# A change to a kernel

A Trainium2 kernel in raw Bass. Each change is traced through the code before it is run; then its result is given, and at the end why.

## The inputs

From the reference program:

~~~python
kernel_name = 'mk_seq_preln_d2_jaxref_r8_7bec94'
~~~

The reference program's inputs, by name, type and shape:

~~~text
L0_attn_hidden_states: float32 [2, 512, 256]
L0_attn_k_cache: float32 [2, 512, 16, 16]
L0_attn_v_cache: float32 [2, 512, 16, 16]
L0_attn_cos: float32 [2, 512, 16]
L0_attn_sin: float32 [2, 512, 16]
L0_attn_Wq: float32 [256, 256]
L0_attn_Wk: float32 [256, 256]
L0_attn_Wv: float32 [256, 256]
L0_attn_Wo: float32 [256, 256]
L0_attn_Wg: float32 [256, 256]
L0_attn_Wb: float32 [256, 16]
L0_attn_conv_wq: float32 [256, 4]
L0_attn_conv_wk: float32 [256, 4]
L0_attn_conv_wv: float32 [256, 4]
L0_attn_norm_w: float32 [16]
L0_ffn_gate_w: float32 [8, 256]
L0_ffn_expert_fc1: float32 [8, 176, 256]
L0_ffn_expert_fc2: float32 [8, 176, 256]
L0_ffn_expert_proj: float32 [8, 256, 176]
L0_ffn_shared_fc1: float32 [704, 256]
L0_ffn_shared_fc2: float32 [704, 256]
L0_ffn_shared_proj: float32 [256, 704]
L0_ffn_shared_gate_w: float32 [1, 256]
L1_attn_Wqkv: float32 [256, 2560]
L1_attn_Wo: float32 [2048, 256]
L1_ffn_gate_w: float32 [16, 256]
L1_ffn_w_gate: float32 [16, 176, 256]
L1_ffn_w_up: float32 [16, 176, 256]
L1_ffn_w_down: float32 [16, 256, 176]
~~~

## The kernel

This version passes the check below. Parts that the changes do not touch are left out, as marked.

~~~python
from contextlib import ExitStack
import numpy as np
import concourse.bass as bass
from concourse import mybir
P = 128
BATCH, SEQ, DIM = 2, 512, 256
TOK = BATCH * SEQ
NT = TOK // P
KD = DIM // P
HALF = TOK // 2
EPS = 1e-5
H0, D0, CONV = 16, 16, 4
CH = 16
# ... lines 14 to 18 left out
SCALE = 0.08838834764831845
SOFTCAP = 30.0
# ... lines 21 to 30 left out
WE = 2 * KD * MOE[0][2] + 2 * DIM
# ... lines 32 to 40 left out
        self.sem, self.n = sem, 0
# ... lines 42 to 44 left out
def build(nc, io):
    ctx = ExitStack()
    with ctx:
        def sb(name, shape, dt=F32):
            return ctx.enter_context(nc.sbuf_tensor(name, shape, dt))
        def sem(name):
            return ctx.enter_context(nc.semaphore(name))
        bank = [ctx.enter_context(nc.psum_tensor(f"bank{i}", [P, 512], F32)) for i in range(8)]
        x_sb = sb("x_sb", [P, NT, DIM])
        xn = sb("xn", [P, NT, DIM])
        xnT = sb("xnT", [P, KD, TOK])
        ident = sb("ident", [P, P])
        causal_t = sb("causal_t", [P, P])
        headmask = sb("headmask", [P, P])
        stats = sb("stats", [P, NT, 6])
        mv = sb("mv", [P, NT, 2])
        std = sb("std", [P, NT])
        rstd = sb("rstd", [P, NT])
        eps_ln = sb("eps_ln", [P, 1])
        warm = sb("warm", [P, 10])
        rw = [sb(f"rw{s}", [P, KD, MOE_GATES[s]]) for s in range(2)]
        tri = [sb(f"tri{s}", [P, MOE[s][0] ** 2]) for s in range(2)]
        w0 = sb("w0", [P, 5, KD, DIM])
        wo0 = sb("wo0", [P, KD, DIM])
        conv_w = sb("conv_w", [P, 3, KD, CONV])
# ... lines 70 to 73 left out
        s_wk = Signal(sem("s_wk"))
        s_wr = Signal(sem("s_wr"))
        s_cst = Signal(sem("s_cst"))
# ... lines 77 to 81 left out
        n_const = 16 * len(consts)
        ln_st, ln_mv, ln_rs = (Signal(sem(f"ln_{n}")) for n in ("st", "mv", "rs"))
        ln_std, ln_xn, ln_tp, ln_xT = (sem(f"ln_{n}") for n in ("std", "xn", "tp", "xT"))
        class Norm:
            def dve(self, dve, arrived):
                for half in range(2):
                    tiles = range(half * 4, half * 4 + 4)
                    for n in tiles:
                        if n % 2 == 0:
                            dve.wait_ge(arrived[n // 2].sem, 16)
                        ln_st.by(nc.vector.bn_stats(stats[:, n, :], x_sb[:, n, :]))
# ... lines 93 to 99 stand in the diff
                    dve.wait_ge(ln_rs.sem, half + 1)
# ... lines 101 to 119 stand in the diff
                    mm.then_inc(ln_tp, 1)
        norm = Norm()
        rest = make_rest(nc, io, sem, sb, arena, bank, dict(
            x_sb=x_sb, xn=xn, xnT=xnT, ident=ident, causal_t=causal_t, stats=stats, mv=mv, std=std, rstd=rstd,
            eps_ln=eps_ln, warm=warm, rw=rw, tri=tri, w0=w0, s_xres=s_xres, s_const=s_const, n_const=n_const,
            ln_st=ln_st, ln_mv=ln_mv, ln_rs=ln_rs, ln_std=ln_std, ln_xn=ln_xn, ln_tp=ln_tp, ln_xT=ln_xT))
# ... lines 126 to 132 stand in the diff
            for j in range(2):
                sp.dma_start(x_sb[:, 2 * j:2 * j + 2, :], io["x"][:, 2 * j:2 * j + 2, :]).then_inc(s_x[j].sem, 16)
# ... lines 135 to 145 stand in the diff
            rest.sp(sp, attn0)
        @block.gpsimd
        def _(pool):
            pool.memset(eps_ln[:], EPS).then_inc(s_eps, 1)
            pool.memset(warm[:, 0:2], 0.0).then_inc(s_eps, 1)
            attn0.pool(pool)
            rest.pool(pool)
        @block.scalar
# ... lines 154 to 166 stand in the diff
        def _(dve):
            norm.dve(dve, s_x)
            attn0.dve(dve)
            rest.dve(dve, attn0)
def make_rest(nc, io, sem, sb, arena, bank, g):
    warm, spare = g["warm"], iter(range(2, 10))
    x_sb, xn, xnT, ident, causal_t, stats, mv, std, rstd, eps_ln, rw, tri, w0 = (
        g[n] for n in ("x_sb", "xn", "xnT", "ident", "causal_t", "stats", "mv", "std", "rstd", "eps_ln", "rw", "tri", "w0"))
    s_xres, s_const, n_const = g["s_xres"], g["s_const"], g["n_const"]
    ln_st, ln_mv, ln_rs, ln_std, ln_xn, ln_tp, ln_xT = (
        g[n] for n in ("ln_st", "ln_mv", "ln_rs", "ln_std", "ln_xn", "ln_tp", "ln_xT"))
    def at(off, n):
        assert off + n <= ARENA
        return arena[:, off:off + n]
# ... lines 181 to 199 left out
    FE, HB = MOE[0][2], MOE[0][2] // 2
# ... lines 201 to 203 left out
    bs = at(15632, 2 * FE).rearrange("p (r n) -> p r n", r=2)
# ... lines 205 to 246 left out
    IT, LAST = [], []
# ... lines 248 to 251 left out
        for half in range(2):
# ... lines 253 to 279 left out
    LN = [(t, 4 + t) for t in range(4)] + 2 * [(0, 1), (2, 3), (4, 5), (6, 7)]
    LN_RES = [1, 2, 3, 4, 5, 6, 7, 8, 10, 10, 12, 12]
    LN_OLD = [0, 0, 0, 0, 2, 4, 2, 4, 5, 6, 7, 8]
    LN_BANK = [bank[7], bank[7], bank[6], bank[6], bank[2], bank[3], bank[2], bank[2], bank[2], bank[2], bank[6], bank[7]]
# ... lines 284 to 309 left out
    s_pl, s_pf, s_tab, s_zf, s_rows, s_we = (sem(f"ds_{n}") for n in ("pl", "pf", "tab", "zf", "rows", "we"))
# ... lines 311 to 318 left out
    cw_dram = nc.dram_tensor("cw_rows", (4, 16, HALF), F32, kind="Internal").ap()
    class Rest:
# ... lines 321 to 328 left out
        def ln_std(self, act, e):
            sl = 2 * (e % 4)
            act.wait_ge(ln_mv.sem, NT + 2 * e + 2)
            nc.scalar.activation(std[:, sl:sl + 2], mv[:, sl:sl + 2, 1], ACT.Sqrt, bias=eps_ln[:]).then_inc(ln_std, 1)
        def ln_norm(self, dve, e):
            sl = 2 * (e % 4)
            dve.wait_ge(ln_std, 2 + e + 1)
# ... lines 336 to 339 left out
            for i, n in enumerate(LN[e]):
                nc.vector.tensor_scalar(xn[:, n, :], x_sb[:, n, :], mv[:, sl + i, 0:1], rstd[:, sl + i:sl + i + 1],
                                        ALU.subtract, ALU.mult).then_inc(ln_xn, 1)
        def ln_turn(self, pe, e):
            pe.wait_ge(ln_xn, NT + 2 * e + 2)
# ... lines 345 to 349 left out
        def ln_evac(self, act, e):
            act.wait_ge(ln_tp, 4 + e + 1)
            if e < 4:
                v6 = xnT[:].rearrange("p k (g b u x) -> p k g b u x", g=2, b=BATCH, u=2)
                dst = v6[:, :, e // 2, :, e % 2, :]
                src = LN_BANK[e][:].rearrange("p (k b x) -> p k b x", k=KD, b=BATCH)
# ... lines 356 to 621 left out
        def sp(self, sp, attn0):
# ... lines 623 to 678 left out
            for M in range(F1, F1END):
                L = M - F1 + NL0
# ... lines 681 to 1095 left out
        def rotate(self, dve, name, src, dst):
# ... lines 1097 to 1099 left out
            nc.vector.tensor_tensor(rt[0:hd, :], src[hd:P, :], sinT[hd:P, :], ALU.mult).then_inc(s_rot, 1)
            nc.vector.tensor_tensor(rt[hd:P, :], src[0:hd, :], sinT[0:hd, :], ALU.mult).then_inc(s_rot, 1)
            nc.vector.tensor_tensor(ru, src[:], cosT, ALU.mult).then_inc(s_rot, 1)
            dve.wait_ge(s_rot, 3 * r + 3)
            nc.vector.tensor_tensor(dst, rt, ru, ALU.add).then_inc(s_qr, 1)
# ... lines 1105 to 1110 left out
        def dve(self, dve, attn0):
            dve.wait_ge(s_const.sem, n_const)
# ... lines 1113 to 1172 left out
            for n in range(NH):
# ... lines 1174 to 1190 left out
                for pair in range(2):
                    dve.wait_ge(s_pv, n * 2 + 1 + pair)
                    o = b_o[pair][:, 0:2 * (DH + 1)].rearrange("p (t d) -> p t d", t=2)
                    nc.vector.reciprocal(rc[:, 2 * pair:2 * pair + 2], o[:, :, DH]).then_inc(s_rc, 1)
# ... lines 1195 to 1252 left out
def make_attn0(nc, io, sem, sb, arena, bank, rest, g):
    xnT, xn, ident, headmask, w0, wo0, conv_w, norm_w = (
        g[n] for n in ("xnT", "xn", "ident", "headmask", "w0", "wo0", "conv_w", "norm_w"))
    x_sb, s_xres, s_wk, s_wr, s_cst, s_const, n_const, ln_xT = (
        g[n] for n in ("x_sb", "s_xres", "s_wk", "s_wr", "s_cst", "s_const", "n_const", "ln_xT"))
    def at(off, n):
        assert off + n <= ARENA
        return arena[:, off:off + n]
    rt = at(0, 4096).rearrange("p (n h x) -> p n h x", n=NT, h=H0)
    qc = at(4096, 2048).rearrange("p (a t) -> p a t", a=KD)
    kq = at(6144, 4096).rearrange("p (u n) -> p u n", u=8)
    XYW = 2 * 2112
    xyf = at(10240, 2 * XYW)
    XO = 10240 + 2 * XYW
    comp = at(XO, 4096).rearrange("p (y j u) -> p y j u", y=2, j=CH)
    kc = at(XO + 4096, 2048).rearrange("p (a t) -> p a t", a=KD)
    vc = at(XO + 6144, 2048).rearrange("p (a t) -> p a t", a=KD)
    ftc = at(XO + 4096, 4096).rearrange("p (u y r) -> p u y r", u=P, y=2)
    NP = KD * BATCH * (SEQ + CONV - 1)
    PADW = SEQ + CONV - 1
# ... lines 1273 to 1279 stand in the diff
    w0f = w0[:].rearrange("p t k n -> p (t k n)")
    tmp = [w0f[:, 0:512], w0f[:, 512:1024]]
    qpre = at(0, 2048).rearrange("p (a t) -> p a t", a=KD)
    qx = at(XO, 4096).rearrange("p (q t) -> p q t", q=4)
    ub = [w0f[:, 1536 + 512 * s:2048 + 512 * s].rearrange("p (q n) -> p q n", q=4) for s in range(2)]
    ubf = w0f[:, 1536:2560]
    gate = xn
    sh = sb("sh", [P, 4, P])
# ... lines 1288 to 1295 stand in the diff
    warm = g["warm"]
    wn = sb("wn", [P, P])
    wz = sb("wz", [P, P])
    qn = sb("qn", [P, P])
    wul = sb("wul", [P, P])
    FO = XO + 14372
# ... lines 1302 to 1305 left out
    eps_l2c = 1e-6
    hmc = lambda h: headmask[:, h * D0:h * D0 + 1]
    hm8 = headmask[:].rearrange("p (h x) -> p h x", x=D0)[:, :, 0]
    s_pz = sem("a0_pz")
    s_pp = sem("a0_pp")
    s_pe = sem("a0_pe")
    s_cv = sem("a0_cv")
    s_cvv = sem("a0_cvv")
    s_sik = sem("a0_sik")
    s_siq = sem("a0_siq")
    s_siv = sem("a0_siv")
    s_sqk = sem("a0_sqk")
    s_sqq = sem("a0_sqq")
    s_b = sem("a0_b")
    s_bs = sem("a0_bs")
    s_ssk = sem("a0_ssk")
    s_ssq = sem("a0_ssq")
    s_w = sem("a0_w")
# ... lines 1324 to 1366 left out
    s_ftt = sem("a0_ftt")
    s_fte = sem("a0_fte")
    s_fo = sem("a0_fo")
# ... lines 1370 to 1376 stand in the diff
    uo = [[bank[0], bank[1]], [bank[2], bank[3]]]
    sacc = [bank[4], bank[5]]
    b_xy, b_fin = bank[6], bank[7]
# ... lines 1380 to 1411 left out
    class Attn0:
# ... lines 1413 to 1415 left out
        def sp(self, sp):
            sp.wait_ge(s_qz, 1)
            sp.wait_ge(s_siq, KD)
            for q in range(4):
                for j in range(4):
# ... lines 1421 to 1443 stand in the diff
                        mm = nc.tensor.matmul(bank[0][:, n * H0:(n + 1) * H0], xnT[:, k, n * P:(n + 1) * P],
                                              w0[:, B_, k, ::D0], start=(k == 0), stop=(k == KD - 1),
                                              skip_group_check=True)
                mm.then_inc(s_b, 1)
            def sums(src, ready, dst, done):
                for a in range(KD):
                    pe.wait_ge(ready, a + 1)
                    for n in range(NT):
                        mm = nc.tensor.matmul(dst[:, n * H0 + a * 8:n * H0 + a * 8 + 8], src[:, a, n * P:(n + 1) * P],
                                              hm8, start=True, stop=True, skip_group_check=True)
                mm.then_inc(done, 1)
            def grams(a, t):
                e = a * 4 + t
# ... lines 1457 to 1475 stand in the diff
                    m = 4 * i + j
# ... lines 1477 to 1494 stand in the diff
                if i == 0:
                    pe.wait_ge(s_cmp, 16)
                if i == 4:
# ... lines 1498 to 1500 left out
                for j in range(4):
                    mm = nc.tensor.transpose(bank[4 + i % 4][:, j * P:(j + 1) * P], comp[:, y, j0 + j, :], ident[:])
# ... lines 1503 to 1549 left out
            def units(i, parts=(0, 1)):
                t, b, hh = fi_of(i)
                n = b * 4 + t
                if 0 in parts:
                    if i == 0:
                        pe.wait_ge(s_el, el_n + 2)
                        pe.wait_ge(s_fta, 8)
# ... lines 1557 to 1563 stand in the diff
                    pe.wait_ge(s_sdd, i + 1)
                    pe.wait_ge(s_sdp, i + 1)
                for hq in parts:
# ... lines 1567 to 1579 left out
            for c in range(NCH):
# ... lines 1581 to 1620 left out
                if c == 27:
                    pe.wait_ge(ln_xT, 4 + 1)
# ... lines 1623 to 1627 left out
        def fin_turn(self, pe, t):
            pe.wait_ge(s_fy, 2 * t + 2)
            if t:
                pe.wait_ge(s_xres.sem, t)
                if t > 1:
                    pe.wait_ge(ln_xT, 4 + 2)
# ... lines 1634 to 1636 left out
        def fin_out(self, pe, t, batches=(0, 1)):
# ... lines 1638 to 1640 left out
            for b in batches:
                for k in range(KD):
                    mm = nc.tensor.matmul(b_fin[:, b * DIM:(b + 1) * DIM], fyt[:, (b * 2 + k) * P:(b * 2 + k + 1) * P],
                                          wo0[:, k, :], start=(k == 0), stop=(k == KD - 1), skip_group_check=True)
            if 1 in batches:
# ... lines 1646 to 1680 stand in the diff
                        qpre[:, a, :].rearrange("p (n u v x) -> p n v u x", n=NT, v=2, u=2)[:, :, :, u, :],
# ... lines 1682 to 1720 stand in the diff
            for i in range(4):
                act.wait_ge(s_ut, 5 + i)
                if i == 0:
                    act.wait_ge(s_pz, 6)
                for jj in range(4):
                    j = 4 * i + jj
                    nc.scalar.copy(ful[1][:, j:CH, :, j].rearrange("p r c -> p c r"),
                                         bank[4 + i][:, jj * P:(jj + 1) * P].rearrange("p (c r) -> p c r", c=8)[:, :, j:CH])
                nc.scalar.copy(pul[:, 4 * i:4 * i + 4].rearrange("p j c i -> p (j c i)"), bank[4 + i][:]).then_inc(s_uz, 1)
            for i in range(4):
                act.wait_ge(s_vt, i + 1)
                nc.scalar.copy(rt[:, 2 * i:2 * i + 2, :, D0:32].rearrange("p n h d -> p (n h) d"),
                               bank[i][:].rearrange("p (m d) -> p m d", d=D0)).then_inc(s_siv, 1)
            for u in range(8):
                act.wait_ge(s_kqm, u + 1)
                nc.scalar.copy(kq[:, u, :], bank[6 + u % 2][:]).then_inc(s_kqe, 1)
            for i in range(4):
                act.wait_ge(s_g, i + 1)
                nc.scalar.activation(gate[:, 2 * i:2 * i + 2, :].rearrange("p n c -> p (n c)"), bank[4 + i % 2][:],
                                     ACT.Sigmoid).then_inc(s_ge, 1)
            for i in range(8):
                y, r0, n = i % 2, i // 2 * 4, 2 if i == 7 else 4
                act.wait_ge(s_ft, i + 1)
                nc.scalar.copy(ftc[:, :, y, r0:r0 + n].rearrange("p u r -> p r u"),
                               b_ft[i % 3][:, 0:n * P].rearrange("p (r u) -> p r u", r=n)).then_inc(s_fta, 1)
            def spread(i):
                t, b, hh = fi_of(i)
                u0 = (b * 4 + t) * 16 + hh * 8
# ... lines 1749 to 1755 stand in the diff
                src = ftc[:, u0:u0 + 8, :, :].rearrange("p u y r -> p (u y) r")
                for c in spread_of(i)[1]:
                    ins = nc.scalar.activation(ftbd[i % 3].rearrange("p h y c r -> p (h y) c r")[:, :, place_c(c), :], src,
                                               ACT.Copy, scale=hmc(c))
                ins.then_inc(s_sda, 1)
            def xye(i):
# ... lines 1762 to 1767 left out
                nc.scalar.copy(xy_x(i), xy_from(i, 0)).then_inc(s_xya, 1)
# ... lines 1769 to 1774 left out
            for c in range(NCH):
                t, c8, par, u, s = c // 8, c % 8, c % 2, c // 4, c // 2 % 2
                if c < NCH - 1:
                    for h in range(2):
# ... lines 1779 to 1783 left out
                        rows = slice(s * 32, s * 32 + 32)
                        src = uo[h][s][rows, 0:256].rearrange("p (j b n) -> p j b n", j=2, b=2)[:, :, 0, :]
                        dst = ub[s][rows, 2 * h:2 * h + 2, 0:64]
# ... lines 1787 to 1819 left out
        def act_std(self, act, t):
            act.wait_ge(s_fss, 2 * t + 2)
            nc.scalar.activation(fst[1], fst[0], ACT.Sqrt).then_inc(s_fsd, 1)
        def act_turn(self, act, t):
            act.wait_ge(s_ftt, t + 1)
            nc.scalar.copy(fyt, b_fin[:]).then_inc(s_fte, 1)
        def pool(self, pool):
            for t in range(3):
                pool.memset(pad[t][:, :, :, 0:CONV - 1], 0.0).then_inc(s_pz, 1)
# ... lines 1829 to 1831 left out
            pool.wait_ge(s_cst.sem, g["n_cst"])
            pool.wait_ge(g["s_id"].sem, 16)
            nc.gpsimd.tensor_copy(place[:, :, 0:D0], ident[:].rearrange("p (h d) -> p h d", d=D0)).then_inc(s_one, 1)
            for e in range(8):
                a, t = e // 4, e % 4
# ... lines 1837 to 1848 stand in the diff
            pool.wait_ge(s_pz, 6)
            for r in range(CH):
                ins = pool.memset(ful[0][:, r, :, r:r + 1], 1.0)
            ins.then_inc(s_pz, 1)
            pool.wait_ge(s_const.sem, n_const)
# ... lines 1854 to 1856 left out
            pool.memset(at(XO, 4096), 0.0).then_inc(s_qz, 1)
# ... lines 1858 to 1860 left out
            for h in range(4):
                rows = slice(32 * h, 32 * h + 32)
# ... lines 1863 to 1870 left out
            nc.gpsimd.tensor_tensor(wz[:], kn[:], beta[:], ALU.mult).then_inc(s_srk, 1)
            pool.wait_ge(s_srk, 2)
            pool.wait_ge(s_b, 1)
# ... lines 1874 to 1876 left out
            def spread(i):
                t, b, hh = fi_of(i)
                u0 = (b * 4 + t) * 16 + hh * 8
# ... lines 1880 to 1886 stand in the diff
                src = ftc[:, u0:u0 + 8, :, :].rearrange("p u y r -> p (u y) r")
                for c in spread_of(i)[2]:
                    ins = nc.gpsimd.tensor_scalar(ftbd[i % 3].rearrange("p h y c r -> p (h y) c r")[:, :, place_c(c), :], src,
                                                  hmc(c), 1.0, ALU.mult, ALU.mult)
# ... lines 1891 to 1898 left out
            def finish_y(t):
# ... lines 1900 to 1902 left out
                nc.gpsimd.tensor_tensor(fsq.rearrange("p (n d) -> p n d", d=D0), ov,
                                        fst[2].unsqueeze(2).to_broadcast([P, 32, D0]), ALU.mult).then_inc(s_fy, 1)
# ... lines 1905 to 1921 left out
                if i in (12, 15):
                    finish_y((i - 12) // 3)
            for t in range(2, 4):
# ... lines 1925 to 1967 stand in the diff
                nc.vector.tensor_tensor(rt[:, n0:n0 + 2, :, 0:D0].rearrange("p n h d -> p (n h) d"),
# ... lines 1969 to 1998 stand in the diff
                    dve.wait_ge(s_wul, 1)
                nc.vector.tensor_tensor(aul[:, 4 * i:4 * i + 4].rearrange("p j c i -> p j (c i)"),
                                        bank[4 + i][:].rearrange("p (j n) -> p j n", j=4),
# ... lines 2002 to 2004 left out
            for m in range(CH + 2):
# ... lines 2006 to 2022 left out
                if i < CH - 1:
                    dve.wait_ge(s_el, el_t[m] - (1 if z >= 1 else 0) - 0 - (0 if z >= 1 else 1))
                    dst = ful[0][:, i + 1:CH, :, 0:w]
                    nc.vector.tensor_tensor(dst, dst, tt, ALU.subtract).then_inc(s_el, 1)
                if z >= 1:
                    dve.wait_ge(s_el, el_z[z] - 1 - (1 if i < CH - 1 else 0))
                    dst = ful[1][:, z:CH, :, 0:z]
                    nc.vector.tensor_tensor(dst, dst, tz, ALU.add).then_inc(s_el, 1)
            dve.wait_ge(s_siv, KD + 4)
            dve.wait_ge(s_srk, 2)
            for n in (0, 4):
                nc.vector.tensor_tensor(rt[:, n, :, D0:32], rt[:, n, :, D0:32],
                                        wz[:, n * H0:(n + 1) * H0].unsqueeze(2).to_broadcast([P, H0, D0]), ALU.mult).then_inc(s_el, 1)
# ... lines 2036 to 2038 left out
            def spread(i):
                t, b, hh = fi_of(i)
                u0 = (b * 4 + t) * 16 + hh * 8
                if i == 0:
# ... lines 2043 to 2049 stand in the diff
                for c in spread_of(i)[0]:
                    ins = nc.vector.tensor_scalar(ftbd[i % 3].rearrange("p h y c r -> p (h y) c r")[:, :, place_c(c), :], src,
                                                  hmc(c), None, ALU.mult)
# ... lines 2053 to 2068 left out
            nc.vector.tensor_scalar(qn[:], bank[6][:, 0:P], eps_l2c, 16e-5, ALU.add, ALU.mult).then_inc(s_w, 1)
# ... lines 2070 to 2075 left out
            for c in range(NCH):
                t, c8, par, u, s = c // 8, c % 8, c % 2, c // 4, c // 2 % 2
                if c < NCH - 1:
                    for h in range(2):
# ... lines 2080 to 2084 left out
                        rows = slice(64 + s * 32, 64 + s * 32 + 32)
                        src = uo[h][s][rows, 0:256].rearrange("p (j b n) -> p j b n", j=2, b=2)[:, :, 1, :]
                        dst = ub[s][rows, 2 * h:2 * h + 2, 64:P]
# ... lines 2088 to 2092 left out
                    for h in range(2):
                        dve.wait_ge(s_su[h], c + 1)
                        dst = sh[:, 2 * h:2 * h + 2, :].rearrange("p q (b n) -> p (q b) n", b=2)
# ... lines 2096 to 2116 left out
        def fin_ss(self, dve, t):
            dve.wait_ge(s_fsq, t + 1)
            nc.vector.tensor_reduce(fst[2], fsq.rearrange("p (n d) -> p n d", d=D0), AX.X, ALU.add).then_inc(s_fss, 1)
            dve.wait_ge(s_fss, 2 * t + 1)
            nc.vector.scalar_tensor_tensor(out=fst[0].rearrange("p (b h) -> p b h", b=2),
                                           in0=fst[2].rearrange("p (b h) -> p b h", b=2), scalar=1.0 / D0,
                                           in1=qn[:].rearrange("p (b t h) -> p b t h", b=2, t=4)[:, :, t, :],
                                           op0=ALU.mult, op1=ALU.add).then_inc(s_fss, 1)
        def fin_ri(self, dve, t):
            dve.wait_ge(s_fsd, t + 1)
            nc.vector.reciprocal(fst[2], fst[1]).then_inc(s_fri, 1)
# ... lines 2128 to 2132 left out
def layouts(inp):
    f = lambda n: np.asarray(inp[n])
    out = {}
    def tiles_of_rows(w):
        pad = -w.shape[0] % P
# ... lines 2138 to 2190 left out
def kernel(**inputs):
# ... lines 2192 to 2195 left out
    io = {n: nc.dram_tensor(f"in_{n}", a.shape, mybir.dt.from_np(a.dtype), kind="ExternalInput").ap()
          for n, a in arrays.items()}
    io["out"] = nc.dram_tensor("out_x", (P, NT, DIM), F32, kind="ExternalOutput").ap()
# ... lines 2199 to 2202 left out
~~~

## The check

Each version is built for the chip and then run in the instruction-level simulator with its race detector on. The run must end, and the outputs must be finite and agree with the reference within bounds. A version can fail by a data race, a semaphore race, a deadlock, NaN or inf, wrong values, a read of memory that it has not written, or a refusal by the build. The simulator fills memory that was never written with NaN and refuses most reads of bytes that still belong to an earlier tile. The race detector takes semaphore waits and drains, with what follows from them, as order. Queue order serves between TensorE's matmuls and transposes, except in the row-tile case below; on another engine it does not order a compute instruction's write after an earlier compute instruction's read, whatever the distance. It also counts as data races, when nothing orders them, two engines on one PSUM bank and 32-partition quadrant, reads included; two matmuls from different row tiles of one tiling mode into one bank and quadrant; and two Pool instructions in which different Q7 cores both read or both write the same 16 partitions, the cores being counted from each operand's start partition. A wait on an engine's compute instruction covers its earlier compute instructions. Most reads of SBUF or PSUM bytes last written under another tensor's name are refused, padding included.

## Change 1, to the kernel above

~~~diff
--- before.py
+++ after.py
@@ -93,7 +93,6 @@
                     for n in tiles:
                         dve.wait_ge(ln_st.sem, n + 1)
                         ln_mv.by(nc.vector.bn_aggr(mv[:, n, :], stats[:, n, :]))
-                for half in range(2):
                     tiles = slice(half * 4, half * 4 + 4)
                     dve.wait_ge(ln_std, half + 1)
                     ln_rs.by(nc.vector.reciprocal(rstd[:, tiles], std[:, tiles]))
@@ -101,19 +100,19 @@
                     for n in range(half * 4, half * 4 + 4):
                         nc.vector.tensor_scalar(xn[:, n, :], x_sb[:, n, :], mv[:, n, 0:1], rstd[:, n:n + 1],
                                                 ALU.subtract, ALU.mult).then_inc(ln_xn, 1)
-            def act(self, act):
-                for half in range(2):
-                    tiles = slice(half * 4, half * 4 + 4)
-                    act.wait_ge(ln_mv.sem, 4 * half + 4)
-                    nc.scalar.activation(std[:, tiles], mv[:, tiles, 1], ACT.Sqrt, bias=eps_ln[:]).then_inc(ln_std, 1)
-                for q in range(2 * KD):
-                    half, k = q // KD, q % KD
+            def act_std(self, act, half):
+                tiles = slice(half * 4, half * 4 + 4)
+                act.wait_ge(ln_mv.sem, 4 * half + 4)
+                nc.scalar.activation(std[:, tiles], mv[:, tiles, 1], ACT.Sqrt, bias=eps_ln[:]).then_inc(ln_std, 1)
+            def act_turn(self, act, half):
+                for k in range(KD):
+                    q = half * KD + k
                     act.wait_ge(ln_tp, q + 1)
                     nc.scalar.copy(xnT[:, k, half * HALF:(half + 1) * HALF], bank[q][:]).then_inc(ln_xT, 1)
-            def pe(self, pe):
-                for q in range(2 * KD):
-                    half, k = q // KD, q % KD
-                    pe.wait_ge(ln_xn, 4 * (half + 1))
+            def pe_turn(self, pe, half):
+                pe.wait_ge(ln_xn, 4 * (half + 1))
+                for k in range(KD):
+                    q = half * KD + k
                     for j in range(4):
                         mm = nc.tensor.transpose(bank[q][:, j * P:(j + 1) * P],
                                                  xn[:, half * 4 + j, k * P:(k + 1) * P], ident[:])
@@ -126,7 +125,7 @@
         attn0 = make_attn0(nc, io, sem, sb, arena, bank, rest, dict(
             warm=warm, xnT=xnT, xn=xn, ident=ident, headmask=headmask, w0=w0, wo0=wo0, conv_w=conv_w, norm_w=norm_w,
             x_sb=x_sb, s_xres=s_xres, s_wk=s_wk, s_wr=s_wr, s_cst=s_cst, n_cst=32, s_id=s_id, s_const=s_const,
-            n_const=n_const, ln_xT=ln_xT))
+            n_const=n_const, ln_xT=ln_xT, norm=norm))
         block = ctx.enter_context(nc.Block())
         @block.sync
         def _(sp):
@@ -135,11 +134,11 @@
             sp.dma_start(ident[:], io["ident"]).then_inc(s_id.sem, 16)
             for j in range(2, 4):
                 sp.dma_start(x_sb[:, 2 * j:2 * j + 2, :], io["x"][:, 2 * j:2 * j + 2, :]).then_inc(s_x[j].sem, 16)
-            sp.dma_start(w0[:, 0], io["w0"][:, 0]).then_inc(s_wk.sem, 16)
+            sp.dma_start(w0[:, 0:2], io["w0"][:, 0:2]).then_inc(s_wk.sem, 16)
             sp.dma_start(headmask[:], io["headmask"]).then_inc(s_cst.sem, 16)
             sp.dma_start(conv_w[:], io["conv_w"]).then_inc(s_cst.sem, 16)
             sp.wait_ge(s_id.sem, 16)
-            sp.dma_start(w0[:, 1:5], io["w0"][:, 1:5]).then_inc(s_wr.sem, 16)
+            sp.dma_start(w0[:, 2:5], io["w0"][:, 2:5]).then_inc(s_wr.sem, 16)
             for dst, name in consts:
                 sp.dma_start(dst[:], io[name]).then_inc(s_const.sem, 16)
             attn0.sp(sp)
@@ -154,13 +153,15 @@
         def _(act):
             act.wait_ge(s_eps, 2)
             nc.scalar.activation(warm[:, 1:2], warm[:, 0:1], ACT.Sqrt)
-            norm.act(act)
+            norm.act_std(act, 0)
+            norm.act_turn(act, 0)
+            norm.act_std(act, 1)
             attn0.act(act)
             rest.act(act, attn0)
         @block.tensor
         def _(pe):
             pe.wait_ge(s_id.sem, 16)
-            norm.pe(pe)
+            norm.pe_turn(pe, 0)
             attn0.pe(pe)
             rest.pe(pe, attn0)
         @block.vector
@@ -1273,7 +1274,7 @@
     pad = [at(XO + 8192 + NP * t, NP).rearrange("p (a b t) -> p a b t", a=KD, b=BATCH) for t in range(3)]
     sq = [at(XO + 8192 + NP * t, 2048).rearrange("p (a t) -> p a t", a=KD) for t in range(2)]
     ftbd = [at(XO + 8192 + 2048 * s, 2048).rearrange("p (h y c r) -> p h y c r", h=8, y=2, c=8) for s in range(3)]
-    kbd = [at(XO + 14372 + 2048 * s, 2048).rearrange("p (b c h j) -> p b c h j", b=BATCH, c=8, h=8) for s in range(3)]
+    kbd = [at(XO + 14372 + 2048 * s, 1024).rearrange("p (b c h j) -> p b c h j", b=BATCH, c=8, h=4) for s in range(3)]
     aul = at(XO + 14372, 2048).rearrange("p (j c i) -> p j c i", j=CH, c=8)
     pul = at(XO + 8192, 2048).rearrange("p (j c i) -> p j c i", j=CH, c=8)
     ful = [at(XO + 14372 + 2048 * (1 + y), 2048).rearrange("p (r c j) -> p r c j", r=CH, c=8) for y in range(2)]
@@ -1288,8 +1289,9 @@
     hdiag = sb("hdiag", [P, 4, D0])
     seed = w0f[:, 1024:1280]
     place = sb("place", [P, 8, 32])
-    cmpt = [w0f[:, 256 * r:256 * (r + 1)].rearrange("p (y n) -> p y n", y=2) for r in range(2)]
+    cmpt = [w0f[:, 256 * r:256 * (r + 1)].rearrange("p (b n) -> p b n", b=BATCH) for r in range(2)]
     evod = sb("evod", [P, 2])
+    hm4 = sb("hm4", [P, 4])
     beta = sb("beta", [P, P])
     kn = sb("kn", [P, P])
     rkn = w0f[:, 1280:1408]
@@ -1370,7 +1372,11 @@
     s_one = sem("a0_one")
     K_, Q_, V_, B_, G_ = range(5)
     NFI = 16
-    KBP, KBA = range(0, 4), range(4, 8)
+    KBP, KBA = range(0, 2), range(2, 4)
+    PROJ = [(0, 0, 0), (1, 0, 0), (0, 0, 1), (1, 0, 1), (0, 1, 0), (0, 1, 1), (1, 1, 0), (1, 1, 1),
+            (2, 0, 0), (2, 0, 1), (2, 1, 0), (2, 1, 1)]
+    def proj_bank(q):
+        return bank[4 + q % 4] if q < 8 else bank[1 + q % 2]
     def spread_of(i):
         a, b = (3, 6) if i < 4 else (1, 4)
         return range(0, a), range(a, b), range(b, 8)
@@ -1421,23 +1427,23 @@
                     o = q % 2 * 64 + j * D0
                     sp.dma_start(qx[32 * j:32 * j + D0, q, :], qc[o:o + D0, q // 2, :]).then_inc(s_qx, 16)
         def pe(self, pe):
-            q = 0
-            for t in range(3):
-                for b in range(BATCH):
-                    if t == 0:
-                        pe.wait_ge(ln_xT, KD * (b + 1))
-                        if b == 0:
-                            pe.wait_ge(s_wk.sem, 16)
-                    if t == 1 and b == 0:
-                        pe.wait_ge(s_wr.sem, 16)
-                    for a in range(KD):
-                        if q >= 4:
-                            pe.wait_ge(s_pe, q - 3)
-                        for k in range(KD):
-                            mm = nc.tensor.matmul(bank[4 + q % 4][:], w0[:, t, k, a * P:(a + 1) * P],
-                                                  xnT[:, k, b * SEQ:(b + 1) * SEQ], start=(k == 0), stop=(k == KD - 1))
-                        mm.then_inc(s_pp, 1)
-                        q += 1
+            def proj(q):
+                t, a, b = PROJ[q]
+                if q == 0:
+                    pe.wait_ge(ln_xT, KD)
+                    pe.wait_ge(s_wk.sem, 16)
+                if q == 2:
+                    pe.wait_ge(ln_xT, 2 * KD)
+                if q == 8:
+                    pe.wait_ge(s_wr.sem, 16)
+                if q in (4, 5, 6, 7):
+                    pe.wait_ge(s_pe, q - 3)
+                if q in (10, 11):
+                    pe.wait_ge(s_pe, q - 1)
+                for k in range(KD):
+                    mm = nc.tensor.matmul(proj_bank(q)[:], w0[:, t, k, a * P:(a + 1) * P],
+                                          xnT[:, k, b * SEQ:(b + 1) * SEQ], start=(k == 0), stop=(k == KD - 1))
+                mm.then_inc(s_pp, 1)
             def betas():
                 for n in range(NT):
                     for k in range(KD):
@@ -1457,19 +1463,21 @@
                 pe.wait_ge(s_kba, e + 1)
                 pe.wait_ge(s_kbp, e + 1)
                 pe.wait_ge(s_siq, a + 1)
-                for b in range(BATCH):
-                    gi = e * 2 + b
+                for g4 in range(2):
+                    gi, rows = e * 2 + g4, slice(64 * g4, 64 * g4 + 64)
                     if gi >= 4:
                         pe.wait_ge(s_cmp, gi - 3)
-                    elif gi == 0:
-                        pe.wait_ge(s_pe, 12)
-                    for y, src in enumerate((kc, qc)):
-                        for r in range(4):
-                            o = b * SEQ + t * P + (r if y == 0 else r % 2 * 2 + r // 2) * 32
-                            mm = nc.tensor.matmul(bank[4 + gi % 4][r * 32:(r + 1) * 32, y * 256:(y + 1) * 256],
-                                                  src[:, a, o:o + 32],
-                                                  kbd[e % 3][:, b, 2 * r:2 * r + 2, :, :].rearrange("p c h j -> p (c h j)"),
-                                                  start=True, stop=True, skip_group_check=True)
+                    else:
+                        pe.wait_ge(s_pe, gi + 5)
+                    for b in range(BATCH):
+                        for y, src in enumerate((kc, qc)):
+                            for r in range(4):
+                                o = b * SEQ + t * P + (r if y == 0 else r % 2 * 2 + r // 2) * 32
+                                dst = bank[4 + gi % 4][r * 32:(r + 1) * 32, b * 256:(b + 1) * 256]
+                                mm = nc.tensor.matmul(dst.rearrange("p (m y j) -> p m y j", m=8, y=2)[:, :, y, :],
+                                                      src[rows, a, o:o + 32],
+                                                      kbd[e % 3][rows, b, 2 * r:2 * r + 2, :, :].rearrange("p c h j -> p (c h) j"),
+                                                      start=True, stop=True, skip_group_check=True)
                     mm.then_inc(s_gr, 1)
             def turn_k(i):
                 for j in range(4):
@@ -1477,18 +1485,29 @@
                     n, a = m // 2, m % 2
                     mm = nc.tensor.transpose(bank[1 + i % 2][:, j * P:(j + 1) * P], kc[:, a, n * P:(n + 1) * P], ident[:])
                 mm.then_inc(s_kt, 1)
+            proj(0)
+            proj(1)
+            g["norm"].pe_turn(pe, 1)
+            for q in range(2, 8):
+                proj(q)
             grams(0, 0)
             grams(0, 1)
+            proj(8)
+            proj(9)
             betas()
             grams(0, 2)
+            proj(10)
             grams(0, 3)
+            proj(11)
             sums(sq[0], s_sqk, bank[3], s_ssk)
             for i in range(4):
                 grams(1, i)
+                if i == 0:
+                    pe.wait_ge(s_pe, 12)
                 if i >= 2:
                     pe.wait_ge(s_rk, i - 1)
                 turn_k(i)
-            pe.wait_ge(s_w, 5)
+            pe.wait_ge(s_w, 6)
             nc.tensor.transpose(bank[3][:, 0:P], wn[:], ident[:]).then_inc(s_wt, 1)
             for i in range(8):
                 y, j0 = i // 4, 4 * (i % 4)
@@ -1557,7 +1576,7 @@
                     if i >= 4 and i % 4 == 0:
                         pe.wait_ge(s_rv, t)
                     if i == 4:
-                        pe.wait_ge(s_w, 6)
+                        pe.wait_ge(s_w, 7)
                     if i >= 5:
                         pe.wait_ge(s_xyd, i)
                     pe.wait_ge(s_sda, i + 1)
@@ -1646,35 +1665,40 @@
                 mm.then_inc(s_fo, 1)
         def act(self, act):
             act.wait_ge(s_pz, 3)
-            def pads(t):
-                for b in range(BATCH):
-                    for a in range(KD):
-                        q = t * 4 + b * 2 + a
-                        act.wait_ge(s_pp, q + 1)
-                        nc.scalar.copy(pad[t][:, a, b, CONV - 1:PADW], bank[4 + q % 4][:]).then_inc(s_pe, 1)
+            act.wait_ge(s_cst.sem, g["n_cst"])
+            def pads(q):
+                t, a, b = PROJ[q]
+                act.wait_ge(s_pp, q + 1)
+                nc.scalar.copy(pad[t][:, a, b, CONV - 1:PADW], proj_bank(q)[:])
+                nc.scalar.activation((kc, qpre, vc)[t][:, a, b * SEQ:(b + 1) * SEQ], proj_bank(q)[:], ACT.Copy,
+                                     scale=conv_w[:, t, a, CONV - 1:CONV]).then_inc(s_pe, 1)
             def kb(e):
                 a, t = e // 4, e % 4
+                if e == 0:
+                    act.wait_ge(s_w, 1)
+                if e % 4 == 0:
+                    act.wait_ge(s_sik, a + 1)
                 if e >= 3:
                     act.wait_ge(s_gr, 2 * (e - 3) + 2)
                 for h in KBA:
                     ins = nc.scalar.activation(
                         kbd[e % 3][:, :, :, h, :],
                         kc[:, a, :].rearrange("p (b t c j) -> p b t c j", b=BATCH, t=4, c=8)[:, :, t, :, :],
-                        ACT.Copy, scale=hmc(h))
+                        ACT.Copy, scale=hm4[:, h:h + 1])
                 ins.then_inc(s_kba, 1)
             def cme(gi):
                 act.wait_ge(s_gr, gi + 1)
                 if gi >= 2:
                     act.wait_ge(s_cmp, gi - 1)
-                act.wait_ge(s_w, 1)
+                act.wait_ge(s_w, 2)
                 nc.scalar.activation(cmpt[gi % 2],
-                                     bank[4 + gi % 4][:].rearrange("p (y e n) -> p y e n", y=2, e=2)[:, :, 0, :],
+                                     bank[4 + gi % 4][:].rearrange("p (b e n) -> p b e n", b=BATCH, e=2)[:, :, 0, :],
                                      ACT.Copy, scale=evod[:, 0:1]).then_inc(s_cme, 1)
             def silu_k(a):
-                act.wait_ge(s_cv, 12 + 4 * a)
+                act.wait_ge(s_cv, (9, 18)[a])
                 nc.scalar.activation(kc[:, a, :], kc[:, a, :], ACT.Silu).then_inc(s_sik, 1)
             def silu_q(a):
-                act.wait_ge(s_cv, 20 + 4 * a)
+                act.wait_ge(s_cv, (12, 24)[a])
                 for u in range(2):
                     ins = nc.scalar.activation(
                         qc[:, a, :].rearrange("p (n v u x) -> p n v u x", n=NT, v=2, u=2)[:, :, :, u, :],
@@ -1682,39 +1706,57 @@
                         ACT.Silu)
                 ins.then_inc(s_siq, 1)
             def silu_v(a):
-                act.wait_ge(s_cvv, 4 * (a + 1))
+                act.wait_ge(s_cvv, 6 * (a + 1))
                 nc.scalar.activation(vc[:, a, :], vc[:, a, :], ACT.Silu).then_inc(s_siv, 1)
+            def cmes(e):
+                cme(2 * e)
+                cme(2 * e + 1)
+            nc.scalar.activation(warm[:, 1:2], warm[:, 0:1], ACT.Silu)
             pads(0)
-            nc.scalar.activation(warm[:, 1:2], warm[:, 0:1], ACT.Silu)
             pads(1)
+            g["norm"].act_turn(act, 1)
+            for q in range(2, 5):
+                pads(q)
             silu_k(0)
-            silu_k(1)
-            act.wait_ge(s_sik, 1)
             kb(0)
             silu_q(0)
-            pads(2)
+            pads(5)
             kb(1)
+            cmes(0)
+            pads(6)
+            silu_k(1)
+            kb(2)
+            pads(7)
+            cmes(1)
+            kb(3)
             silu_q(1)
-            act.wait_ge(s_sik, 2)
-            for e in range(8):
-                cme(2 * e)
-                cme(2 * e + 1)
-                if e + 2 < 8:
-                    kb(e + 2)
-                if e == 3:
-                    act.wait_ge(s_b, 1)
-                    nc.scalar.activation(beta[:], bank[0][:, 0:P], ACT.Sigmoid).then_inc(s_bs, 1)
-                    act.wait_ge(s_siq, 2)
-                    for a in range(KD):
-                        for u in range(2):
-                            ins = nc.scalar.activation(
-                                sq[1][:, a, :].rearrange("p (n u v x) -> p n u v x", n=NT, v=2, u=2)[:, :, u, :, :],
-                                qc[:, a, :].rearrange("p (n v u x) -> p n v u x", n=NT, v=2, u=2)[:, :, :, u, :],
-                                ACT.Square)
-                        ins.then_inc(s_sqq, 1)
+            cmes(2)
+            kb(4)
+            pads(8)
+            pads(9)
+            cmes(3)
+            kb(5)
+            pads(10)
+            pads(11)
+            act.wait_ge(s_b, 1)
+            nc.scalar.activation(beta[:], bank[0][:, 0:P], ACT.Sigmoid).then_inc(s_bs, 1)
+            cmes(4)
+            kb(6)
+            act.wait_ge(s_siq, 2)
+            for a in range(KD):
+                for u in range(2):
+                    ins = nc.scalar.activation(
+                        sq[1][:, a, :].rearrange("p (n u v x) -> p n u v x", n=NT, v=2, u=2)[:, :, u, :, :],
+                        qc[:, a, :].rearrange("p (n v u x) -> p n v u x", n=NT, v=2, u=2)[:, :, :, u, :],
+                        ACT.Square)
+                ins.then_inc(s_sqq, 1)
+            cmes(5)
+            kb(7)
+            cmes(6)
+            cmes(7)
             act.wait_ge(s_wt, 1)
             nc.scalar.copy(wul[:], bank[3][:, 0:P]).then_inc(s_wul, 1)
-            act.wait_ge(s_w, 3)
+            act.wait_ge(s_w, 4)
             nc.scalar.activation(kn[:], rkn[:], ACT.Sqrt).then_inc(s_srk, 1)
             silu_v(0)
             silu_v(1)
@@ -1749,7 +1791,7 @@
                 if i == 0:
                     act.wait_ge(s_fta, 8)
                     act.wait_ge(s_el, el_n + 3)
-                    act.wait_ge(s_cvv, 8)
+                    act.wait_ge(s_cvv, 12)
                     act.wait_ge(s_ssq, 1)
                 if i >= 3:
                     act.wait_ge(s_xy, i - 2)
@@ -1837,12 +1879,18 @@
                 pool.wait_ge(s_sik, a + 1)
                 if e >= 3:
                     pool.wait_ge(s_gr, 2 * (e - 3) + 2)
+                if e == 0:
+                    pool.wait_ge(s_w, 1)
                 for h in KBP:
                     ins = nc.gpsimd.tensor_scalar(
                         kbd[e % 3][:, :, :, h, :],
                         kc[:, a, :].rearrange("p (b t c j) -> p b t c j", b=BATCH, t=4, c=8)[:, :, t, :, :],
-                        hmc(h), 1.0, ALU.mult, ALU.mult)
+                        hm4[:, h:h + 1], 1.0, ALU.mult, ALU.mult)
                 ins.then_inc(s_kbp, 1)
+                if e in (3, 5):
+                    a = (e - 3) // 2
+                    pool.wait_ge(s_sik, a + 1)
+                    nc.gpsimd.tensor_tensor(sq[0][:, a, :], kc[:, a, :], kc[:, a, :], ALU.mult).then_inc(s_sqk, 1)
             pool.wait_ge(s_gr, 16)
             pool.memset(ful[0], 0.0).then_inc(s_pz, 1)
             pool.memset(ful[1], 0.0).then_inc(s_pz, 1)
@@ -1880,7 +1928,7 @@
                 if i == 0:
                     pool.wait_ge(s_fta, 8)
                     pool.wait_ge(s_el, el_n + 3)
-                    pool.wait_ge(s_cvv, 8)
+                    pool.wait_ge(s_cvv, 12)
                     pool.wait_ge(s_ssq, 1)
                 if i >= 3:
                     pool.wait_ge(s_xy, i - 2)
@@ -1925,43 +1973,40 @@
                 finish_sq(t)
                 finish_y(t)
         def dve(self, dve):
-            def tap_op(t, a, tap, xc, sig, base, bs=slice(0, BATCH)):
-                src = pad[t][:, a, bs, tap:tap + SEQ]
-                dst = xc[:, a, :].rearrange("p (b t) -> p b t", b=BATCH)[:, bs, :]
-                w = conv_w[:, t, a, tap:tap + 1]
-                if tap == 0:
-                    ins = nc.vector.tensor_scalar(dst, src, w, None, ALU.mult)
-                else:
-                    dve.wait_ge(sig, base + tap)
-                    ins = nc.vector.scalar_tensor_tensor(out=dst, in0=src, scalar=w, in1=dst, op0=ALU.mult, op1=ALU.add)
-                ins.then_inc(sig, 1)
+            def taps(q):
+                t, a, b = PROJ[q]
+                sig, base = (s_cv, 3 * q) if q < 8 else (s_cvv, 3 * (q - 8))
+                dst = (kc, qpre, vc)[t][:, a, b * SEQ:(b + 1) * SEQ]
+                dve.wait_ge(s_pe, q + 1)
+                for tap in range(CONV - 1):
+                    if tap:
+                        dve.wait_ge(sig, base + tap)
+                    nc.vector.scalar_tensor_tensor(out=dst, in0=pad[t][:, a, b, tap:tap + SEQ], scalar=conv_w[:, t, a, tap:tap + 1],
+                                                   in1=dst, op0=ALU.mult, op1=ALU.add).then_inc(sig, 1)
             dve.wait_ge(s_pz, 3)
             dve.wait_ge(s_cst.sem, g["n_cst"])
+            mask = headmask[:].rearrange("p (q x) -> p q x", x=D0)[:, :, 0]
+            nc.vector.tensor_tensor(hm4[:], mask[:, 0:4], mask[:, 4:8], ALU.add).then_inc(s_w, 1)
             par = headmask[:].rearrange("p (q s x) -> p s q x", s=2, x=D0)[:, :, :, 0]
-            for b in range(BATCH):
-                for a in range(KD):
-                    dve.wait_ge(s_pe, b * 2 + a + 1)
-                    for tap in range(CONV):
-                        tap_op(0, a, tap, kc, s_cv, 4 * (b * 2 + a), slice(b, b + 1))
-            for a in range(KD):
-                dve.wait_ge(s_pe, 7 + a)
-                for tap in range(CONV):
-                    tap_op(1, a, tap, qpre, s_cv, 16 + 4 * a)
             nc.vector.tensor_reduce(evod[:], par, AX.X, ALU.add).then_inc(s_w, 1)
             def cmp_(gi):
-                a, t, b = gi // 8, gi // 2 % 4, gi % 2
-                n = b * 4 + t
+                e, g4 = gi // 2, gi % 2
+                a, t = e // 4, e % 4
                 dve.wait_ge(s_cme, gi + 1)
                 dve.wait_ge(s_gr, gi + 1)
                 if gi == 0:
-                    dve.wait_ge(s_w, 1)
-                for y in range(2):
-                    dst = comp[:, y, :, n * 16 + a * 8:n * 16 + a * 8 + 8].rearrange("p j h -> p h j")
+                    dve.wait_ge(s_w, 2)
+                for b in range(BATCH):
+                    u0 = (b * 4 + t) * H0 + a * 8 + g4 * 4
                     ins = nc.vector.scalar_tensor_tensor(
-                        out=dst, in0=bank[4 + gi % 4][:, y * 256 + P:(y + 1) * 256].rearrange("p (h j) -> p h j", h=8),
-                        scalar=evod[:, 1:2], in1=cmpt[gi % 2][:, y, :].rearrange("p (h j) -> p h j", h=8),
+                        out=comp[:, :, :, u0:u0 + 4].rearrange("p y j h -> p h (y j)"),
+                        in0=bank[4 + gi % 4][:, b * 256 + P:(b + 1) * 256].rearrange("p (h x) -> p h x", h=4),
+                        scalar=evod[:, 1:2], in1=cmpt[gi % 2][:, b, :].rearrange("p (h x) -> p h x", h=4),
                         op0=ALU.mult, op1=ALU.add)
                 ins.then_inc(s_cmp, 1)
+            def cmps(e):
+                cmp_(2 * e)
+                cmp_(2 * e + 1)
             def rke(i):
                 dve.wait_ge(s_kt, i + 1)
                 n0 = 2 * i
@@ -1969,30 +2014,34 @@
                                         bank[1 + i % 2][:].rearrange("p (m d) -> p m d", d=D0),
                                         wz[:, n0 * H0:(n0 + 2) * H0].unsqueeze(2).to_broadcast([P, 32, D0]),
                                         ALU.mult).then_inc(s_rk, 1)
-            for a in range(KD):
-                dve.wait_ge(s_sik, a + 1)
-                nc.vector.tensor_tensor(sq[0][:, a, :], kc[:, a, :], kc[:, a, :], ALU.mult).then_inc(s_sqk, 1)
-            for e in range(8):
-                cmp_(2 * e)
-                cmp_(2 * e + 1)
-                if e == 0:
-                    dve.wait_ge(s_pe, 12)
-                for q in (2 * e, 2 * e + 1) if e < 4 else ():
-                    tap_op(2, q // 4, q % 4, vc, s_cvv, q // 4 * 4)
-                if e == 3:
-                    dve.wait_ge(s_ssk, 1)
-                    nc.vector.tensor_scalar(qn[:], bank[3][:, 0:P], eps_l2c, None, ALU.add).then_inc(s_w, 1)
-                    dve.wait_ge(s_w, 2)
-                    nc.vector.reciprocal(rkn[:], qn[:]).then_inc(s_w, 1)
-                    dve.wait_ge(s_w, 3)
-                    dve.wait_ge(s_bs, 1)
-                    nc.vector.tensor_tensor(wn[:], rkn[:], beta[:], ALU.mult).then_inc(s_w, 1)
-                    dve.wait_ge(s_w, 4)
-                    nc.vector.tensor_scalar(wz[:], wn[:], -1.0, None, ALU.mult).then_inc(s_w, 1)
-                    dve.wait_ge(s_w, 5)
-                    dve.wait_ge(s_siq, 2)
-                if e >= 4:
-                    rke(e - 4)
+            for q in range(6):
+                taps(q)
+            cmps(0)
+            taps(6)
+            cmps(1)
+            taps(7)
+            cmps(2)
+            taps(8)
+            cmps(3)
+            taps(9)
+            taps(10)
+            taps(11)
+            dve.wait_ge(s_ssk, 1)
+            nc.vector.tensor_scalar(qn[:], bank[3][:, 0:P], eps_l2c, None, ALU.add).then_inc(s_w, 1)
+            dve.wait_ge(s_w, 3)
+            nc.vector.reciprocal(rkn[:], qn[:]).then_inc(s_w, 1)
+            cmps(4)
+            dve.wait_ge(s_w, 4)
+            dve.wait_ge(s_bs, 1)
+            nc.vector.tensor_tensor(wn[:], rkn[:], beta[:], ALU.mult).then_inc(s_w, 1)
+            dve.wait_ge(s_w, 5)
+            nc.vector.tensor_scalar(wz[:], wn[:], -1.0, None, ALU.mult).then_inc(s_w, 1)
+            dve.wait_ge(s_w, 6)
+            dve.wait_ge(s_siq, 2)
+            rke(0)
+            for e in range(5, 8):
+                cmps(e)
+                rke(e - 4)
             for i in range(4):
                 dve.wait_ge(s_ut, i + 1)
                 if i == 0:
@@ -2043,7 +2092,7 @@
                     dve.wait_ge(s_fta, 8)
                     dve.wait_ge(s_el, el_n + 3)
                     dve.wait_ge(s_ssq, 1)
-                    dve.wait_ge(s_cvv, 8)
+                    dve.wait_ge(s_cvv, 12)
                 if i >= 3:
                     dve.wait_ge(s_xy, i - 2)
                 src = ftc[:, u0:u0 + 8, :, :].rearrange("p u y r -> p (u y) r")
~~~

### Trace

1. The hunks in order.
 - `Norm.dve`: its two half loops become one. `act`/`pe` split into `act_std`, `act_turn`, `pe_turn` (ln_std, ln_tp, ln_xT, banks 0-3).
 - DMA: `w0[:, 0:2]` on s_wk, `w0[:, 2:5]` on s_wr.
 - `kbd` has h=4 (1024 columns). `cmpt` becomes (b n). New `hm4`. `KBP`/`KBA` are two heads each.
 - `PROJ`, `proj_bank`: V projections go to banks 1 and 2.
 - PE: new order; `grams` uses 64-row halves with one bank per `g4`.
 - Act: `pads(q)` also writes the last tap into kc/qpre/vc. New waits on s_cv, s_cvv, s_w.
 - Pool: `sq[0]` moves here (s_sqk).
 - DVE: three taps per q, hm4, a new `cmp_` layout and a new order. s_cvv waits go 8 to 12, s_w waits up by one.

2. Norm. Act runs `act_std(0)`, `act_turn(0)`, `act_std(1)`. DVE half 0 needs ln_std 1, which needs ln_mv 4, produced earlier in half 0. Half 1 needs ln_std 2, after `act_turn(0)`, which needs ln_tp 1 and 2 from `pe_turn(0)` after ln_xn 4. No cycle. `pe_turn(1)` comes after `proj(0)`, `proj(1)`. Those need ln_xT 2 and s_wk only, and read t=0 and t=1 on b=0, exactly the `w0[:, 0:2]` DMA. `act_turn(1)` comes after `pads(0)`, `pads(1)`, which need s_pp 1 and 2. It closes. The second write to `warm[:, 1:2]` follows the ln_tp waits, which descend from act_std(0)'s increment, so it is ordered after the first.

3. Projection banks. q=4..7 reuse banks 4-7 and wait s_pe 1..4. q=8 writes bank 1, read by `act_turn(0)`; `proj(0)` waited ln_xT 2. q=9 writes bank 2, read by `act_turn(1)`; `proj(2)` waited ln_xT 4. q=10 waits s_pe 9 and q=11 waits s_pe 10, the readers of q=8 and q=9. `turn_k(0)` into bank 1 waits s_pe 12. `betas` reads w0[:, 3] after s_wr in `proj(8)`. All hold.

4. Convolution. Act copies the raw value to pad[3:515] and writes dst = raw times tap 3, then increments s_pe. DVE waits `s_pe, q + 1`, then adds taps 0, 1, 2 in place with waits base+1 and base+2. Zero columns come from Pool under s_pz 3, conv_w under s_cst 32. Are the silu thresholds right? kc a=0 is q=0 and 2, covered by 9. kc a=1 is q=4 and 5, covered by 18. qpre a=0 is q=1 and 3, covered by 12. a=1 is q=6 and 7, covered by 24. vc a=0 is q=8 and 9, covered by 6; a=1 by 12. They match.

5. Arena. NP = 2060. pad0 is XO+8192..10252, pad1 to 12312, pad2 to 14372. `sq[0][:,0]` covers pad0 elements 0..1023 (a=0 spans 0..1029). Pool waits s_sik 1, behind s_cv 9, after the a=0 readers. `sq[0][:,1]` waits s_sik 2, behind s_cv 18, after q=4 and 5. `sq[1]` lies in pad1 and follows s_siq 2, behind s_cv 24. `rkn` is w0f 1280:1408, in the V weights; DVE writes it after `taps(11)`, so after proj(11). `cmpt` is w0f 0:512, the K weights; cme(0) follows s_gr 1, later than q=5. `rt` over `qpre` waits s_siq 2 before `rke(0)`. No overlap is open.

6. Gram values. kbd rows 64·g4.. hold heads 4·g4+h, because hm4[p,h] = mask[p,h] + mask[p,h+4] selects one head in each half. Contraction over 64 rows therefore gives 4 heads. The rhs is (c h)=8 by 16. The destination is (m y j) = 8·2·16 = 256 columns at b·256, so 128 columns per c, laid out (h y j). `cme` reads e=0 and `cmp_` reads e=1, b·256+128..256, as (h 4, x 32). The comp output (y j) merges since 16·128 = 2048 is the y stride. u0 = n·16 + a·8 + g4·4. Shapes [P,4,32] agree. Each region has start=True and stop=True, so cleared bits lose no sum.

7. Row tiles. Are two row tiles put into one bank and quadrant? gi = 2e+g4: g4=0 writes banks 4 and 6, g4=1 writes 5 and 7, always. Reuse waits s_cmp gi-3 (gi=4 waits 1, gi=15 waits 12). First use waits s_pe gi+5: bank 4 waits 5, after pads(4), and bank 7 waits 8. The later full transposes wait s_cmp 16. Could gi=1's s_gr increment satisfy a wait for gi=0? The Trainium skill's TensorE page says matmuls complete in program order even across row tiles, and that one increment on the last is sound. Start rows 0 and 64 and output starts 0/32/64/96 are legal by that page's rule.

8. PSUM collisions. Act reads the bank in `cme`; DVE waits `s_cme, gi + 1`. PE returns after s_cmp. Bank 3: sums follow ln_xT 4, the DVE read follows s_ssk, and wn's transpose follows s_w 6. No pair is unordered.

9. Queue walk for deadlock.
 - cmps(0) needs s_gr 2, so kb(0), s_siq 1, s_pe 6: all before cmes(0) on Act; and kbp 1, from Pool behind s_sik 1, also before cmes(0) on Act.
 - grams(0,1) needs kb(1) and s_pe 7 and 8: pads(6), then silu_k(1) on s_cv 18 (taps 0-5, before cmps(0)), then pads(7).
 - cmes(1) needs s_cmp 1 and 2. taps(7), then silu_q(1) at 24.
 - cmes(2) needs grams(0,2) (kb(2), s_cmp 2) and s_cmp 3, 4.
 - Before grams(0,3) comes proj(10) on s_pe 9; pads(8) precedes cmes(3).
 - PE's sums need s_sqk 2, from Pool at e=5, which needs s_gr 6 (grams(0,2)) and s_sik 2: already issued.
 - grams(1,0) needs kb(4), s_cmp 5 and 6. Act's cmes(4) needs s_cmp 7 and 8 from cmps(3). DVE's s_ssk and s_bs come before cmps(4) and wn respectively.
 - kb(7) needs s_gr 10. cmes(6) needs s_cmp 11 and 12 from cmps(5), which follows rke(0) on s_kt 1.
 - turn_k(2) needs s_rk 1 and turn_k(3) needs s_rk 2, from rke(1) after cmps(5).
 Every chain ends.

10. kbd and s_w. kb(e), e≥3, waits for grams(e-3) on both engines. kb(0) waits s_w 1 for hm4, kb(4) s_sik 2. s_w counts hm4 1, evod 2, qn 3, rkn 4, wn 5, wz 6, later qn 7. The other printed waits are 2 in cme, 2 to 6 on DVE, 4 for kn, 6 for wn, 7 in `units`: consistent. Any s_w wait in left-out lines cannot be judged. Pool's sq operands all start at partition 0, so each core stays on its own partitions. hm4 adds 16 bytes per partition, too little to sum.

11. Weighing. No printed line gives a failure. The riskiest new access is the 64-row gram matmul beside its other row tile. It is closed by `bank[4 + gi % 4]`, whose parity fixes the bank per row tile, and by the s_cmp and s_pe waits. What remains is left-out waits on renumbered semaphores. The forecast is a pass.

Verdict before the run: it passes the check (chance of passing: 82 in 100).

### Result

The version passed the check.

## Why change 1 passed

A near version deadlocked:

~~~text
DeadlockException: Deadlock detected!
simulate(): machine quiescent with 43 timeline(s) still parked — deadlock:
  core 0 I-1417: parked on SemWait { wait: SyncWait { sync_type: semaphore, id: 206, ant_name: Some("a0_gr"), wait_mode: sem_ge_imm, wait_value: Some(1), wait_reg: None }, receive_overhead_ns: 4 }
  core 0 I-2902: parked on SemWait { wait: SyncWait { sync_type: semaphore, id: 188, ant_name: Some("a0_pe"), wait_mode: sem_ge_imm, wait_value: Some(8), wait_reg: None }, receive_overhead_ns: 29 }
[cut]
~~~

From that version to this one:

~~~diff
--- before.py
+++ after.py
@@ -1468,6 +1468,6 @@
                     if gi >= 4:
                         pe.wait_ge(s_cmp, gi - 3)
-                    elif gi == 0:
-                        pe.wait_ge(s_pe, 8)
+                    else:
+                        pe.wait_ge(s_pe, gi + 5)
                     for b in range(BATCH):
                         for y, src in enumerate((kc, qc)):
~~~

The change interleaves grams with projections, so the order among `s_pe`, `s_gr` and `s_cmp` is the easiest thing to break. On Act, `cmes(0)` stands after `pads(5)`, so `s_pe` can be only 6 when `cme(0)` waits `s_gr` 1.

The passing line `pe.wait_ge(s_pe, gi + 5)` asks 5 for gi=0 and 6 for gi=1. `pads(4)` and `pads(5)` supply both. With `s_gr` 2, `cmes(0)` finishes and Act reaches `pads(6)` and `pads(7)`, giving the 7 and 8 that gi=2 and gi=3 need. Each value is also exactly the release of the bank that gram first overwrites, 4 to 7, so the exact wait loses no protection.

The near version asked `pe.wait_ge(s_pe, 8)` at gi=0. The eighth increment comes from `pads(7)`, queued on Act behind `cmes(0)`, which needs the gram PE had not issued. The message fits: I-1417 parked on a0_gr at 1 is likely Act's `cme(0)`, and I-2902 on a0_pe at 8 likely PE's gi=0 wait. The message prints no engines.

The deciding rule comes from the code: a wait may not need an increment queued behind a wait on its own result. That hang would bind in-order queues on a chip too (not run).

The trace in hindsight. The forecast was right. Step 9 decided it: it puts `s_pe` 6 before `cmes(0)` and takes 7 and 8 only at grams(0,1), the cycle the near version closed. Step 7 supplied the other half, that `s_pe` gi+5 frees exactly the bank gi writes. The arena, threshold and semaphore counts recompute as stated. Step 10 left open `s_w` waits in left-out lines; the pass settles that none of them fails in the simulator. Step 7's row-tile argument is likewise accepted by the checker, with the chip not run.

To carry over. When work is interleaved across two in-order queues, take each wait value, find the instruction that supplies that increment, and check that it is not queued behind a wait on the waiter's own result. One early wait for the last of several bank releases can deadlock where a wait per bank does not.
